# Six residual layers: two attentions, two recurrences, ternary MLP, mixture of experts

A Trainium2 kernel in raw Bass, and a series of changes to it. Each change is traced through the code, then its result is given.

The kernel holds 2048 tokens of width 128 as 16 tiles in `x_tok` and takes them through stages A to F; `run` appends each stage's function to the instruction stream of its engine. Every stage normalises with `ln_dve` and `ln_pool`; where it needs the transposed form, `ln_pe` transposes through banks 6 and 7 and `ln_act`, or in stage E's second norm `e_act` itself, takes the result to `xnT`. Stage A handles tiles in pairs, stage D one batch entry per step, and stage F runs turns of one token chunk for one expert, with four hidden blocks each. The eight PSUM banks, the arena and the rings are reused within and between stages, and counting semaphores order every reuse between engines. The semaphores `a_x`, `d_diag` and `f_left` each begin with one count from a `dve.nop()`, so the waits on them are one above the number of finished instructions they stand for.

## The inputs

The reference program's inputs, by name, type and shape:

~~~text
x: float32 [64, 32, 128]
ctx_1024: float32 [64, 257, 128]
mask_Bx1xSxS2_bk1: bool [64, 1, 32, 257]
L0_xattn_Wk: float32 [128, 128]
L0_xattn_Wv: float32 [128, 128]
L0_xattn_bv: float32 [128]
L0_xattn_Wq: float32 [128, 128]
L0_xattn_bq: float32 [128]
L0_xattn_Wo: float32 [128, 128]
L0_xattn_bo: float32 [128]
L0_attn_w_in: float32 [256, 128]
L0_attn_b_in: float32 [256]
L0_attn_w_dt: float32 [128, 128]
L0_attn_b_dt: float32 [128]
L0_attn_A_log: float32 [128, 16]
L0_attn_w_B: float32 [16, 128]
L0_attn_b_B: float32 [16]
L0_attn_w_C: float32 [16, 128]
L0_attn_b_C: float32 [16]
L0_attn_D: float32 [128]
L0_attn_w_out: float32 [128, 128]
L0_attn_b_out: float32 [128]
L0_attn_gamma: float32 [128]
L0_attn_beta: float32 [128]
L0_ffn_w1: float32 [512, 128]
L0_ffn_conv_w: float32 [512, 1, 3]
L0_ffn_conv_b: float32 [512]
L0_ffn_w2: float32 [128, 512]
L1_xattn_w_q: float32 [128, 128]
L1_xattn_b_q: float32 [128]
L1_xattn_w_k: float32 [128, 128]
L1_xattn_b_k: float32 [128]
L1_xattn_w_v: float32 [128, 128]
L1_xattn_b_v: float32 [128]
L1_xattn_w_o: float32 [128, 128]
L1_xattn_b_o: float32 [128]
L1_attn_xp_mu: float32 [128]
L1_attn_xp_W1: float32 [160, 128]
L1_attn_xp_W2: float32 [128, 160]
L1_attn_x_bias: float32 [5, 128]
L1_attn_r_W: float32 [512, 128]
L1_attn_w_A: float32 [64, 128]
L1_attn_w_B: float32 [512, 64]
L1_attn_w_b: float32 [512]
L1_attn_k_W: float32 [512, 128]
L1_attn_v_W: float32 [128, 128]
L1_attn_g_A: float32 [64, 128]
L1_attn_g_B: float32 [128, 64]
L1_attn_g_b: float32 [128]
L1_attn_bonus: float32 [4, 128]
L1_attn_gn_w: float32 [128]
L1_attn_gn_b: float32 [128]
L1_attn_o_W: float32 [128, 128]
L1_ffn_router_w: float32 [128, 8]
L1_ffn_router_b: float32 [8]
L1_ffn_w1: float32 [8, 128, 1024]
L1_ffn_w2: float32 [8, 512, 128]
~~~

## The kernel

This version passes the check below. Parts that the changes do not touch are left out, as marked.

~~~python
from contextlib import ExitStack
import numpy as np
import concourse.bass as bass
from concourse import mybir
ALU = mybir.AluOpType
ACT = mybir.ActivationFunctionType
AX = mybir.AxisListType
F32 = mybir.dt.float32
BF16 = mybir.dt.bfloat16
U8 = mybir.dt.uint8
P = 128
B, S, D = 64, 32, 128
T = B * S
NT = T // P
CH = 512
NC = T // CH
TPC = CH // P
K2 = 257
K2P = 258
KW = 86
NSTATE = 16
HID = 512
NH, DK = 16, 8
RH = 4
NE = 8
EPS = 1e-5
MAGIC = 1.5 * 2.0 ** 23
NEG = -(2.0 ** 100)
WCOLS = [("wqT", 128), ("wk", 128), ("wvT", 128), ("woT", 128),
# ... lines 30 to 34 left out
VCOLS = [("bq", 1), ("bv", 1), ("bin", 2), ("bdt", 1), ("alog", 16), ("Dskip", 1),
# ... lines 36 to 38 left out
RCOLS = [("bo", 128), ("bout", 128), ("gamma", 128), ("beta", 128), ("xbo", 128),
         ("bB", 16), ("bC", 16), ("rb", 8)]
CCOLS = [("ident", 128), ("headsel", 128), ("negsel", 128), ("levels", 5 * 64), ("expert", 9 * 128), ("evals", 8), ("ones", 32)]
def columns(cols):
    at, out = 0, {}
    for name, n in cols:
        out[name] = (at, n)
        at += n
    return out, at
WAT, WN = columns(WCOLS)
VAT, VN = columns(VCOLS)
RAT, RN = columns(RCOLS)
CAT, CN = columns(CCOLS)
LEVELS = [1, 2, 4, 8, 16]
def shape_constants():
    c = np.zeros((P, CN), np.float32)
    at = lambda n: slice(CAT[n][0], CAT[n][0] + CAT[n][1])
    p = np.arange(P)
    c[:, at("ident")] = np.eye(P)
# ... lines 58 to 67 left out
def build_program(nc, x_d, ctxn_d, ctxT_d, mask_d, w_d, v_d, r_d, c_d, we_d, out_d, stop="F"):
    with ExitStack() as ctx:
        def sb(name, shape, dt=F32):
            return ctx.enter_context(nc.sbuf_tensor(name, shape, dt))
        sems = {}
        def sem(name):
            if name not in sems:
                sems[name] = ctx.enter_context(nc.semaphore(name))
            return sems[name]
        psum = ctx.enter_context(nc.psum_tensor("psum", [P, 8 * CH], F32))
        bank = [psum[:, i * CH:(i + 1) * CH] for i in range(8)]
        def banks(i, n):
            return psum[:, i * CH:(i + n) * CH]
        W = sb("weights", [P, WN])
        V = sb("vectors", [P, VN])
        R = sb("rows", [P, RN])
        C = sb("constants", [P, CN])
        x_tok = sb("x_tok", [P, NT, D])
        xn_tok = sb("xn_tok", [P, NT, D])
        xnT = sb("xnT", [P, T])
# ... lines 88 to 91 left out
        zeros = sb("zeros", [P, CH], BF16)
        neg_half = sb("neg_half", [P, TPC])
        AR = 28800
        arena = sb("arena", [P, AR])
        ring = sb("ring", [P, 4, 4 * 3 * D])
        RING_AT = AR - 4 * 4 * K2P
        ctxT_ring = [arena[:, RING_AT + j * 4 * K2P:RING_AT + (j + 1) * 4 * K2P] for j in range(4)]
        def w(name, lo=0, hi=None, rows=P):
            a, n = WAT[name]
            return W[0:rows, a + lo:a + (n if hi is None else hi)]
        def vec(name, j=0):
            return V[:, VAT[name][0] + j:VAT[name][0] + j + 1]
        def row(name):
            return R[:, RAT[name][0]:RAT[name][0] + RAT[name][1]]
        def const(name, lo=0, hi=None):
            a, n = CAT[name]
            return C[:, a + lo:a + (n if hi is None else hi)]
        ident = const("ident")
        class Room:
            def __init__(self, at=0):
                self.at = at
            def take(self, n, dt=F32):
                words = n if dt == F32 else (n + 1) // 2
                a = arena[:, self.at:self.at + words]
                self.at += words
                assert self.at <= AR, self.at
                return a if dt == F32 else a.bitcast(dt)
        chain = {"dve": 0, "act": 0, "pool": 0}
        def link(eng, name, ins):
            chain[name] += 1
            ins.then_inc(sem(name + "_chain"), 1)
            eng.wait_ge(sem(name + "_chain"), chain[name])
        def ln_dve(dve, k, src, ready):
            for c in range(NC):
                ready(c)
                for t in range(4 * c, 4 * c + 4):
                    ins = dve.bn_stats(ln_st[:, t, :], src[:, t, :])
                link(dve, "dve", ins)
                for t in range(4 * c, 4 * c + 4):
                    ins = dve.bn_aggr(ln_mv[:, t, :], ln_st[:, t, :])
                link(dve, "dve", ins)
                dve.tensor_scalar(ln_var[:, 4 * c:4 * c + 4], ln_mv[:, 4 * c:4 * c + 4, 1], EPS, None,
                                  ALU.add).then_inc(sem("ln_var"), 1)
            for c in range(NC):
                dve.wait_ge(sem("ln_rstd"), NC * k + c + 1)
                for t in range(4 * c, 4 * c + 4):
                    ins = dve.tensor_scalar(xn_tok[:, t, :], src[:, t, :], ln_mv[:, t, 0:1],
                                            ln_rstd[:, t:t + 1], ALU.subtract, ALU.mult)
                ins.then_inc(sem("ln_xn"), 1)
        def ln_pool(pool, k):
            for c in range(NC):
                pool.wait_ge(sem("ln_var"), NC * k + c + 1)
                pool.tensor_tensor(ln_rstd[:, 4 * c:4 * c + 4], ln_var[:, 4 * c:4 * c + 4], neg_half[:, :],
                                   ALU.pow).then_inc(sem("ln_rstd"), 1)
        def ln_pe(pe, k, kt):
            for c in range(NC):
                pe.wait_ge(sem("ln_xn"), NC * k + c + 1)
                if c >= 2:
                    pe.wait_ge(sem("ln_T"), NC * kt + c - 1)
                for t in range(4):
                    ins = pe.transpose(bank[6 + c % 2][:, t * P:(t + 1) * P], xn_tok[:, 4 * c + t, :], ident)
                ins.then_inc(sem("ln_tr"), 1)
        def ln_act(act, kt):
            for c in range(NC):
                act.wait_ge(sem("ln_tr"), NC * kt + c + 1)
                act.activation(xnT[:, c * CH:(c + 1) * CH], bank[6 + c % 2][:, :], ACT.Copy)\
                   .then_inc(sem("ln_T"), 1)
# ... lines 159 to 171 left out
        def a_load(sp, j, g):
            sp.dma_start(a_ctxn[j][0:KW], ctxn_d[bass.ds(g, 1), :, :].rearrange("g p (b k d) -> p (g b) k d", b=4, k=3))\
              .then_inc(sem(f"a_ctx{j}"), 16)
            sp.dma_start(a_ctxT[j], ctxT_d[bass.ds(g, 1), :, :].rearrange("g p k -> p (g k)"))\
              .then_inc(sem(f"a_ctx{j}"), 16)
        def a_sp(sp):
            for j in range(4):
                a_load(sp, j, j)
            with sp.Fori(0, NT // 4 - 1) as r:
                i = r * 4
                for j in range(4):
                    sp.wait_ge(sem("a_pv"), i + j + 1)
                    a_load(sp, j, i + 4 + j)
        def a_pe(pe):
            ln_pe(pe, 0, 0)
            for c in range(NC):
                pe.wait_ge(sem("ln_T"), c + 1)
                pe.matmul(bank[c][:, :], w("wqT"), xnT[:, c * CH:(c + 1) * CH], start=True, stop=True)\
                  .then_inc(sem("a_qproj"), 1)
            pe.wait_ge(sem("a_qT"), NC)
            with pe.Fori(0, NT // 4) as r:
                i = r * 4
                for pair in (0, 2):
                    pe.wait_ge(sem("a_x"), i + pair + 1)
                    for u in (0, 1):
                        pe.matmul(bank[6 + u][:, 0:P], w("wk"), a_qT[:, bass.ds((i + pair + u) * P, P)],
                                  start=True, stop=True).then_inc(sem("a_q"), 1)
                    for u in (0, 1):
                        j = pair + u
                        pe.wait_ge(sem(f"a_ctx{j}"), i * 8 + 32)
                        pe.wait_ge(sem("a_qk"), i + j + 1)
                        for b in range(4):
                            ins = pe.matmul(bank[u][32 * b:32 * b + 32, 0:K2], a_qk[u][:, 32 * b:32 * b + 32],
                                            a_ctxT[j][:, b * K2P:b * K2P + K2], start=True, stop=True)
                        ins.then_inc(sem("a_s"), 1)
                    for u in (0, 1):
                        pe.wait_ge(sem("a_pn"), i + pair + u + 1)
                        for k in range(3):
                            ins = pe.transpose(bank[2 + u][0:KW, k * P:(k + 1) * P],
                                               a_pn[u][:, k * KW:(k + 1) * KW], ident)
                        ins.then_inc(sem("a_t"), 1)
                    for u in (0, 1):
                        j = pair + u
                        pe.wait_ge(sem("a_pT"), i + j + 1)
                        for b in range(4):
                            for k in range(3):
# ... lines 218 to 220 left out
                    for u in (0, 1):
                        pe.wait_ge(sem("a_cx"), i + pair + u + 1)
                        pe.matmul(bank[6 + u][:, P:2 * P], w("wvT"), a_cx[u], start=True, stop=True)\
                          .then_inc(sem("a_v"), 1)
                    for u in (0, 1):
                        pe.wait_ge(sem("a_av"), i + pair + u + 1)
                        pe.matmul(bank[6 + u][:, 2 * P:3 * P], a_av[u], w("woT"), start=True, stop=True)\
                          .then_inc(sem("a_o"), 1)
# ... lines 229 to 241 left out
                    act.wait_ge(sem("a_max"), i + u + 1)
                    act.activation(a_p[u][:, 0:K2], bank[u][:, 0:K2], ACT.Exp, bias=a_nmax[u],
                                   accum_out=a_sum[u]).then_inc(sem("a_exp"), 1)
                for u in (0, 1):
                    act.wait_ge(sem("a_t"), i + u + 1)
                    act.activation(a_pT[u][0:KW], bank[2 + u][0:KW, 0:3 * P].rearrange("p (k n) -> p k n", k=3),
                                   ACT.Copy).then_inc(sem("a_pT"), 1)
                for u in (0, 1):
                    act.wait_ge(sem("a_v"), i + u + 1)
                    act.activation(a_av[u], bank[6 + u][:, P:2 * P], ACT.Identity, bias=vec("bv"))\
                       .then_inc(sem("a_av"), 1)
        def a_pool(pool):
            ln_pool(pool, 0)
        def a_dve(dve):
            dve.wait_ge(sem("x_load"), 16)
            ln_dve(dve, 0, x_tok, lambda c: None)
            for u in (0, 1):
                ins = dve.memset(a_pn[u][:, K2:3 * KW], 0.0)
            link(dve, "dve", ins)
            dve.wait_ge(sem("row_load"), 16)
            link(dve, "dve", dve.tensor_tensor(x_tok[:, :, :], x_tok[:, :, :],
                                               row("bo").unsqueeze(1).broadcast_to([P, NT, D]), ALU.add))
            dve.nop().then_inc(sem("a_x"), 1)
            with dve.Fori(0, NT // 2) as r:
                i = r * 2
                for u in (0, 1):
                    dve.wait_ge(sem("a_s"), i + u + 1)
                    dve.tensor_reduce(a_nmax[u], bank[u][:, 0:K2], AX.X, ALU.max, negate=True)\
                       .then_inc(sem("a_max"), 1)
                for u in (0, 1):
                    dve.wait_ge(sem("a_exp"), i + u + 1)
                    dve.reciprocal(a_rs[u], a_sum[u]).then_inc(sem("a_rs"), 1)
                for u in (0, 1):
                    dve.wait_ge(sem("a_rs"), i + u + 1)
                    dve.tensor_scalar(a_pn[u][:, 0:K2], a_p[u][:, 0:K2], a_rs[u], None, ALU.mult)\
                       .then_inc(sem("a_pn"), 1)
                for u in (0, 1):
                    dve.wait_ge(sem("a_pv"), i + u + 1)
                    dve.tensor_copy(a_cx[u], bank[4 + u][:, 0:P]).then_inc(sem("a_cx"), 1)
                for u in (0, 1):
                    dve.wait_ge(sem("a_o"), i + u + 1)
                    xt = x_tok[:, bass.ds(i + u, 1), :].rearrange("p a d -> p (a d)")
                    dve.tensor_tensor(xt, bank[6 + u][:, 2 * P:3 * P], xt, ALU.add)\
                       .then_inc(sem("a_x"), 1)
        rb_ = Room()
        b_xs, b_z, b_dt, b_dtx, b_y = (rb_.take(T) for _ in range(5))
        b_t1, b_t2 = (rb_.take(T) for _ in range(2))
        b_a = [rb_.take(T) for _ in range(2)]
        HT = T // 2
# ... lines 291 to 296 left out
        def steps(a):
            return a.rearrange("p (b s) -> p b s", s=S)
        def b_pool(pool):
# ... lines 300 to 302 left out
            pool.tensor_tensor(xn_tok[:, :, :], xn_tok[:, :, :],
                               row("bout").unsqueeze(1).broadcast_to([P, NT, D]), ALU.add)\
                .then_inc(sem("b_res"), 1)
            pool.tensor_tensor(x_tok[:, :, :], x_tok[:, :, :],
                               row("beta").unsqueeze(1).broadcast_to([P, NT, D]), ALU.add)\
                .then_inc(sem("b_res"), 1)
# ... lines 309 to 356 left out
                act.activation(b_xs[:, c * CH:(c + 1) * CH], bank[c], ACT.Identity, bias=vec("bin", 0))\
                   .then_inc(sem("b_xs"), 1)
                act.wait_ge(sem("b_zp"), c + 1)
                act.activation(b_z[:, c * CH:(c + 1) * CH], bank[4 + c % 2], ACT.Silu, bias=vec("bin", 1))\
                   .then_inc(sem("b_z"), 1)
            for c in range(NC):
                act.wait_ge(sem("b_relu"), c + 1)
                act.activation(b_t1[:, c * CH:(c + 1) * CH], bank[c], ACT.Abs, bias=vec("bdt"))\
                   .then_inc(sem("b_abs"), 1)
            act.activation(b_aexp, V[:, VAT["alog"][0]:VAT["alog"][0] + NSTATE], ACT.Exp)\
               .then_inc(sem("b_aexp"), 1)
            act.wait_ge(sem("b_abs"), NC)
            link(act, "act", act.activation(b_t2, b_t1, ACT.Exp, scale=-1.0))
            act.activation(b_t1, b_t2, ACT.Ln, bias=1.0).then_inc(sem("b_log1p"), 1)
            act.wait_ge(sem("b_dt"), 1)
            act.wait_ge(sem("b_azero"), 1)
            for n in range(NSTATE):
                if n >= 2:
                    act.wait_ge(sem("b_scan"), 2 * (n - 1))
                act.activation(steps(b_a[n % 2])[:, :, 1:S], steps(b_dt)[:, :, 1:S], ACT.Exp,
                               scale=b_aneg[:, n:n + 1]).then_inc(sem("b_a"), 1)
        def b_dve(dve):
            ln_dve(dve, 1, x_tok, lambda c: dve.wait_ge(sem("a_x"), TPC * (c + 1) + 1))
            for j in range(2):
                ins = dve.memset(steps(b_a[j])[:, :, 0], 0.0)
            ins.then_inc(sem("b_azero"), 1)
            for c in range(NC):
                dve.wait_ge(sem("b_dtp"), c + 1)
                dve.tensor_scalar(b_dt[:, c * CH:(c + 1) * CH], bank[c], vec("bdt"), 0.0, ALU.add, ALU.max)\
                   .then_inc(sem("b_relu"), 1)
            dve.wait_ge(sem("b_aexp"), 1)
            link(dve, "dve", dve.tensor_scalar(b_aneg, b_aexp, -1.0, None, ALU.mult))
            dve.wait_ge(sem("b_log1p"), 1)
            link(dve, "dve", dve.tensor_tensor(b_dt, b_dt, b_t1, ALU.add))
            dve.tensor_tensor(b_dtx, b_dt, b_xs, ALU.mult).then_inc(sem("b_dt"), 1)
            dve.tensor_scalar(b_y, b_xs, vec("Dskip"), None, ALU.mult).then_inc(sem("b_skip"), 1)
            dve.wait_ge(sem("b_dt"), 1)
            dve.wait_ge(sem("row_load"), 16)
            bB, bC = row("bB"), row("bC")
            for n in range(NSTATE):
                for hf in (0, 1):
                    q = 2 * n + hf
                    half = slice(hf * HT, (hf + 1) * HT)
                    dve.wait_ge(sem("b_B"), q + 1)
                    if q >= 2:
# ... lines 402 to 426 left out
            for c in range(NC):
                dve.wait_ge(sem("b_out"), c + 1)
                dve.tensor_tensor(b_pre[:, 4 * c:4 * c + 4, :], bank[c].rearrange("p (t d) -> p t d", d=D),
                                  xn_tok[:, 4 * c:4 * c + 4, :], ALU.add).then_inc(sem("b_pre"), 1)
            ln_dve(dve, 2, b_pre, lambda c: dve.wait_ge(sem("b_pre"), c + 1))
            for c in range(NC):
                tiles = slice(4 * c, 4 * c + 4)
                dve.wait_ge(sem("ln_xn"), 2 * NC + c + 1)
                dve.tensor_tensor(b_pre[:, tiles, :], xn_tok[:, tiles, :],
                                  row("gamma").unsqueeze(1).broadcast_to([P, TPC, D]), ALU.mult)\
                   .then_inc(sem("b_gam"), 1)
            for c in range(NC):
                tiles = slice(4 * c, 4 * c + 4)
                dve.wait_ge(sem("b_gam"), c + 1)
                dve.tensor_tensor(x_tok[:, tiles, :], x_tok[:, tiles, :], b_pre[:, tiles, :], ALU.add)\
                   .then_inc(sem("x_done"), 1)
        rc = Room()
# ... lines 444 to 459 left out
        def quant_scales(dve, at, n, which):
            m, s, d = c_m[:, at:at + n], c_s[:, at:at + n], c_dq[:, at:at + n]
            link(dve, "dve", dve.tensor_scalar(m, m, 1e-5, None, ALU.max))
            link(dve, "dve", dve.reciprocal(s, m))
            dve.tensor_scalar(d, m, 1.0 / 127.0, c_wmean[:, which:which + 1], ALU.mult, ALU.mult)
            link(dve, "dve", dve.tensor_scalar(s, s, 127.0, None, ALU.mult))
        def c_pool(pool):
            ln_pool(pool, 3)
        def c_dve(dve):
# ... lines 469 to 480 left out
            for k, (name, f, q) in enumerate((("w1T", c_w1f, c_w1q), ("w2T", c_w2f, c_w2q))):
                link(dve, "dve", dve.tensor_scalar(f, w(name), c_winv[:, k:k + 1], MAGIC, ALU.mult, ALU.add))
                link(dve, "dve", dve.tensor_scalar(f, f, MAGIC, 1.0, ALU.subtract, ALU.min))
                dve.tensor_scalar(q, f, -1.0, None, ALU.max).then_inc(sem("c_wq"), 1)
            ln_dve(dve, 3, x_tok, lambda c: dve.wait_ge(sem("x_done"), c + 1))
            for c in range(NC):
                tiles = slice(4 * c, 4 * c + 4)
# ... lines 488 to 490 left out
                quant_scales(dve, 4 * c, 4, 0)
                dve.nop().then_inc(sem("c_scale"), 1)
                for t in range(4 * c, 4 * c + 4):
                    ins = dve.tensor_scalar(c_qf[:, t, :], xn_tok[:, t, :], c_s[:, t:t + 1], MAGIC, ALU.mult, ALU.add)
# ... lines 495 to 518 left out
            for g in range(NC):
# ... lines 520 to 524 left out
                quant_scales(dve, NT + 4 * g, 4, 1)
                dve.nop().then_inc(sem("c_scale2"), 1)
                for t in range(4):
                    dve.wait_ge(sem("c_q2f"), 4 * g + t + 1)
# ... lines 529 to 531 left out
                for t in range(4):
                    tt = 4 * g + t
                    dve.wait_ge(sem("c_o"), tt + 1)
                    ins = dve.scalar_tensor_tensor(out=x_tok[:, tt, :], in0=bank[6 + t % 2][:, 0:D],
                                                   scalar=c_dq[:, NT + tt:NT + tt + 1], in1=x_tok[:, tt, :],
                                                   op0=ALU.mult, op1=ALU.add)
                    ins.then_inc(sem("c_x"), 1)
                dve.wait_ge(sem("c_x"), 4 * g + 4)
                dve.nop().then_inc(sem("x_done"), 1)
        def c_pe(pe):
            pe.wait_ge(sem("c_wsum"), 1)
# ... lines 543 to 569 left out
            def to_tokens(tt):
                for j in range(4):
                    ins = pe.transpose(bank[tt % 4][:, j * P:(j + 1) * P], c_hs[j][:, tt * P:(tt + 1) * P], ident)
                ins.then_inc(sem("c_ht"), 1)
# ... lines 574 to 599 left out
            def silu(j):
                act.wait_ge(sem("c_right"), j + 1)
                act.activation(c_hs[j], c_t[j % 2], ACT.Silu).then_inc(sem("c_hs"), 1)
# ... lines 603 to 639 left out
        STEPS = B // 4 - 1
# ... lines 641 to 657 left out
        def d_pool(pool):
            ln_pool(pool, 4)
            pool.wait_ge(sem("ln_xn"), 5 * NC)
            pool.tensor_tensor(x_tok[:, :, :], x_tok[:, :, :],
                               row("xbo").unsqueeze(1).broadcast_to([P, NT, D]), ALU.add)\
                .then_inc(sem("d_xbo"), 1)
            pool.wait_ge(sem("d_qT"), NC)
            def operands(b, j, r):
                pool.wait_ge(sem(f"d_ctx{j}"), r * 80 + 80)
                pool.tensor_tensor(d_qb[j % 2].rearrange("p (h s) -> p h s", h=4),
                                   const("headsel").rearrange("p (h s) -> p h s", h=4),
                                   d_qT[:, bass.ds(b * S, S)].unsqueeze(1).broadcast_to([P, 4, S]),
                                   ALU.mult)
                pool.tensor_copy(d_mb[j % 2][:, 0:K2], d_msk[j][:, 0:K2]).then_inc(sem("d_mb"), 1)
# ... lines 672 to 680 left out
        def d_pe(pe):
# ... lines 682 to 688 left out
            def project_k(b, j, r):
                pe.wait_ge(sem(f"d_ctx{j}"), r * 80 + 80)
                pe.wait_ge(sem("d_v"), b)
                pe.matmul(bank[7][:, 0:K2P], w("xk"), ctxT_ring[j][:, 0:K2P], start=True, stop=True)\
                  .then_inc(sem("d_kp"), 1)
            def project_v(b, j):
                pe.wait_ge(sem("d_kT"), b + 1)
                for k in range(3):
                    ins = pe.matmul(bank[7][0:KW, k * P:(k + 1) * P], ctxT_ring[j][:, k * KW:(k + 1) * KW],
                                    w("xv"), start=True, stop=True)
                ins.then_inc(sem("d_vp"), 1)
            def scores(b, j, half, first=False):
                if half == 0:
                    pe.wait_ge(sem("d_mb"), b + 1)
                if not first:
                    pe.wait_ge(sem("d_exp"), b * 2 - 1 + half)
                for c in (2 * half, 2 * half + 1):
                    rows = slice(32 * c, 32 * c + 32)
                    pe.matmul(bank[c][:, 0:K2], d_qb[j % 2][rows, :], d_kT[j % 2][rows, 0:K2], start=True, stop=False)
                    ins = pe.matmul(bank[c][:, 0:K2], d_neg[rows, :], d_mb[j % 2][rows, 0:K2], start=False, stop=True)
                ins.then_inc(sem("d_s"), 1)
            def transposed(b, j, c):
                if c % 2 == 0:
                    pe.wait_ge(sem("d_pn"), b * 2 + 1 + c // 2)
                if c >= 2:
                    pe.wait_ge(sem("d_pT"), b * 3 + c - 1)
                for k in range(3):
                    ins = pe.transpose(bank[4 + c % 2][0:KW, k * P:(k + 1) * P],
                                       d_p[j % 2][:, c, k * KW:(k + 1) * KW], ident)
                ins.then_inc(sem("d_t"), 1)
            def averages(b, j):
                pe.wait_ge(sem("d_pT"), b * 3 + 3)
                pe.wait_ge(sem("d_pT3"), b + 1)
                pe.wait_ge(sem("d_diag"), b + 1)
                for k in range(3):
                    for c in range(4):
                        ins = pe.matmul(bank[6][32 * c:32 * c + 32, 0:P], d_v[j % 2][0:KW, k, 32 * c:32 * c + 32],
                                        d_pT[0:KW, c, k, :], start=(k == 0), stop=(k == 2))
                ins.then_inc(sem("d_pv"), 1)
            def step(b, j, r, last=False):
                n, jn, rn = b + 1, (j + 1) % 4, r + (j + 1) // 4
                if not last:
                    project_k(n, jn, rn)
                transposed(b, j, 0)
                transposed(b, j, 1)
                if not last:
                    project_v(n, jn)
                transposed(b, j, 2)
                if not last:
                    scores(n, jn, 0)
                transposed(b, j, 3)
                averages(b, j)
                if not last:
                    scores(n, jn, 1)
            project_k(0, 0, 0)
            project_v(0, 0)
# ... lines 745 to 760 left out
            def projections(b, j):
                act.wait_ge(sem("d_kp"), b + 1)
                act.activation(d_kT[j % 2], bank[7][:, 0:K2P], ACT.Identity, bias=vec("xbk")).then_inc(sem("d_kT"), 1)
                act.wait_ge(sem("d_vp"), b + 1)
                act.activation(d_v[j % 2][0:KW], bank[7][0:KW, 0:3 * P].rearrange("p (k n) -> p k n", k=3), ACT.Copy)\
                   .then_inc(sem("d_v"), 1)
            def exps(b, j, half):
                act.wait_ge(sem("d_max"), b * 2 + 1 + half)
                for c in (2 * half, 2 * half + 1):
                    ins = act.activation(d_p[j % 2][:, c, 0:K2], bank[c][:, 0:K2], ACT.Exp,
                                         bias=d_nmax[j % 2][:, c:c + 1], accum_out=d_sum[j % 2][:, c:c + 1])
                ins.then_inc(sem("d_exp"), 1)
# ... lines 773 to 789 left out
        def d_dve(dve):
            ln_dve(dve, 4, x_tok, lambda c: dve.wait_ge(sem("x_done"), NC + c + 1))
            dve.tensor_copy(d_neg, const("negsel")).then_inc(sem("d_neg"), 1)
            for u in range(2):
# ... lines 794 to 799 left out
            def maxima(b, j, half):
                dve.wait_ge(sem("d_s"), b * 2 + 1 + half)
                cs = slice(2 * half, 2 * half + 2)
                dve.tensor_reduce(d_nmax[j % 2][:, cs],
                                  banks(2 * half, 2).rearrange("p (c k) -> p c k", c=2)[:, :, 0:K2],
                                  AX.X, ALU.max, negate=True).then_inc(sem("d_max"), 1)
            def normalised(b, j, half):
                cs = slice(2 * half, 2 * half + 2)
                dve.wait_ge(sem("d_exp"), b * 2 + 1 + half)
                dve.reciprocal(d_rs[j % 2][:, cs], d_sum[j % 2][:, cs]).then_inc(sem("d_rs"), 1)
                dve.wait_ge(sem("d_rs"), b * 2 + 1 + half)
                for c in (2 * half, 2 * half + 1):
                    ins = dve.tensor_scalar(d_p[j % 2][:, c, 0:K2], d_p[j % 2][:, c, 0:K2],
                                            d_rs[j % 2][:, c:c + 1], None, ALU.mult)
                ins.then_inc(sem("d_pn"), 1)
            def step(b, j, last=False):
                for c in range(3):
                    dve.wait_ge(sem("d_t"), b * 4 + c + 1)
                    dve.tensor_copy(d_pT[0:KW, c], bank[4 + c % 2][0:KW, 0:3 * P]
                                    .rearrange("p (k n) -> p k n", k=3)).then_inc(sem("d_pT"), 1)
                if not last:
                    maxima(b + 1, (j + 1) % 4, 0)
                dve.wait_ge(sem("d_pv"), b + 1)
                dve.scalar_tensor_tensor(out=d_tmp, in0=bank[6][:, 0:P], scalar=vec("xbv"), in1=const("headsel"),
                                         op0=ALU.add, op1=ALU.mult).then_inc(sem("d_diag"), 1)
                if not last:
                    maxima(b + 1, (j + 1) % 4, 1)
                    normalised(b + 1, (j + 1) % 4, 0)
                dve.wait_ge(sem("d_diag"), b + 2)
                dve.tensor_reduce(d_aT[:, bass.ds(b * S, S)], d_tmp.rearrange("p (h s) -> p s h", h=4),
                                  AX.X, ALU.add).then_inc(sem("d_aT"), 1)
                if not last:
                    normalised(b + 1, (j + 1) % 4, 1)
            dve.nop().then_inc(sem("d_diag"), 1)
            maxima(0, 0, 0)
            maxima(0, 0, 1)
            normalised(0, 0, 0)
            normalised(0, 0, 1)
            with dve.Fori(0, STEPS) as r:
                for j in range(4):
                    step(r * 4 + j, j)
            for j in range(4):
                step(STEPS * 4 + j, j, last=(j == 3))
            dve.wait_ge(sem("d_xbo"), 1)
            for c in range(NC):
                dve.wait_ge(sem("d_out"), c + 1)
                dve.tensor_tensor(x_tok[:, 4 * c:4 * c + 4, :], bank[c].rearrange("p (t d) -> p t d", d=D),
                                  x_tok[:, 4 * c:4 * c + 4, :], ALU.add).then_inc(sem("x_done"), 1)
        re_ = Room()
        e_r, e_k, e_e = (re_.take(RH * T) for _ in range(3))
        e_vT, e_sg = re_.take(T), re_.take(T)
        flat = ring[:, :, :].rearrange("p a b -> p (a b)")
        e_delta, e_xlA = flat[:, 0:T], flat[:, T:2 * T]
        e_xi = [flat[:, 2 * T + i * CH:2 * T + (i + 1) * CH] for i in range(2)]
        e_tan = [flat[0:64, 2 * T + (2 + i) * CH:2 * T + (3 + i) * CH] for i in range(2)]
        e_xlB = xn_tok[:, :, :].rearrange("p t d -> p (t d)")
# ... lines 856 to 859 left out
        MIX = ("r", "w", "k", "v", "g")
# ... lines 861 to 882 left out
        def chunk(a, c):
            return a[:, c * CH:(c + 1) * CH]
        def head_chunk(a, h, c):
            return a[:, h * T + c * CH:h * T + (c + 1) * CH]
        def sides(a, n):
            return a.rearrange("p (b s n) -> p b s n", s=2, n=n)
# ... lines 889 to 912 left out
            def product(lhsT, rhs, m=P):
                if o[0] >= 6:
                    e, n = out_count[o[0] - 6]
                    pe.wait_ge(sem("e_left_" + e), n)
                ins = pe.matmul(bank[2 + o[0] % 6][0:m, :], lhsT, rhs, start=True, stop=True)
                ins.then_inc(sem("e_out"), 1)
                o[0] += 1
# ... lines 920 to 1050 left out
        def e_dve(dve):
            dve.memset(zeros[:, :], 0.0).then_inc(sem("zeros"), 1)
            ln_dve(dve, 5, x_tok, lambda c: dve.wait_ge(sem("x_done"), 2 * NC + c + 1))
            dve.wait_ge(sem("ln_T"), 4 * NC)
            xs_, ds_ = steps(xnT[:, :]), steps(e_delta)
# ... lines 1056 to 1114 left out
            for c in range(NC):
                dve.tensor_tensor(chunk(e_w, c), bank[4 + c], chunk(e_w, c), ALU.add).then_inc(sem("e_oT"), 1)
            ln_dve(dve, 6, banks(0, 4).rearrange("p (t d) -> p t d", d=D), lambda c: dve.wait_ge(sem("e_ot"), c + 1))
            dve.wait_ge(sem("e_sg"), 1)
            for c in range(NC):
                dve.wait_ge(sem("ln_T"), 4 * NC + c + 1)
                dve.tensor_tensor(chunk(e_w, c), chunk(e_w, c), chunk(e_sg, c), ALU.mult).then_inc(sem("e_gated"), 1)
            for c in range(NC):
                dve.wait_ge(sem("e_proj"), c + 1)
                dve.tensor_tensor(x_tok[:, 4 * c:4 * c + 4, :], bank[c].rearrange("p (t d) -> p t d", d=D),
                                  x_tok[:, 4 * c:4 * c + 4, :], ALU.add).then_inc(sem("x_done"), 1)
        rf = Room()
        f_ind = rf.take(NT * NE).rearrange("p (t e) -> p t e", e=NE)
# ... lines 1128 to 1135 left out
        JOBS = 5
        TURNS = NE // 2
        def over_experts(a):
            return a.unsqueeze(2).broadcast_to([P, NT, NE])
# ... lines 1140 to 1148 left out
        def f_pool(pool):
            ln_pool(pool, 7)
        def f_pe(pe):
            ln_pe(pe, 7, 5)
            for c in range(NC):
                pe.wait_ge(sem("ln_T"), 5 * NC + c + 1)
                for t in range(4):
                    tt = 4 * c + t
                    ins = pe.matmul(bank[0][:, tt * NE:(tt + 1) * NE], xnT[:, tt * P:(tt + 1) * P], w("router"),
                                    start=True, stop=True)
            ins.then_inc(sem("f_logits"), 1)
            for c in range(NC):
                pe.matmul(bank[4 + c], zeros[:, 0:P], zeros[:, :], start=True, stop=False, skip_group_check=True)
            pe.wait_ge(sem("f_ind"), 1)
            for tt in range(NT):
                ins = pe.transpose(banks(0, 4)[0:NE, tt * P:(tt + 1) * P], f_ind[:, tt, :], ident)
            ins.then_inc(sem("f_indp"), 1)
            pe.wait_ge(sem("f_indT"), 1)
            def token_mask(e, c, pair):
                pe.matmul(bank[2 * pair], f_sel[:, bass.ds(e * P, P)], chunk(f_indT, c), start=True, stop=True)\
                  .then_inc(sem("f_bc"), 1)
            def hidden(u, v, c, slot, j, pair):
                m = u * JOBS + 1 + j
                pe.wait_ge(sem("f_left"), m)
                weights = ring[:, slot, :]
                pe.matmul(bank[2 * pair], weights[:, j * P:(j + 1) * P], f_xe[v % 2], start=True, stop=True)\
                  .then_inc(sem("f_A"), 1)
                pe.matmul(bank[2 * pair + 1], weights[:, HID + j * P:HID + (j + 1) * P], f_xe[v % 2],
                          start=True, stop=True).then_inc(sem("f_G"), 1)
            def down(u, c, slot, j, last=False):
                pe.wait_ge(sem("f_left"), u * JOBS + 3 + j)
                for t in range(4):
                    ins = pe.matmul(bank[4 + c][:, t * P:(t + 1) * P], f_h[j][:, t * P:(t + 1) * P],
                                    ring[:, slot, 2 * HID + j * P:2 * HID + (j + 1) * P],
                                    start=False, stop=(j == 3), skip_group_check=True)
                if j == 3:
                    ins.then_inc(sem("f_y"), 1)
            token_mask(0, 0, 0)
            with pe.Fori(0, TURNS) as r:
                for v in range(8):
                    slot, c = v // 4, v % 4
                    u = r * 8 + v
                    pair = lambda j: (v * JOBS + 1 + j) % 2
                    if c == 0:
                        pe.wait_ge(sem(f"f_w{slot}"), r * 16 + 16)
                    pe.wait_ge(sem("f_left"), u * JOBS + 2)
                    hidden(u, v, c, slot, 0, pair(0))
                    for j in range(1, 4):
                        hidden(u, v, c, slot, j, pair(j))
                        down(u, c, slot, j - 1)
                    pe.wait_ge(sem("f_left"), u * JOBS + 5)
                    token_mask(r * 2 + (v + 1) // 4, (c + 1) % 4, pair(4))
                    down(u, c, slot, 3)
        def f_act(act):
            ln_act(act, 5)
            act.wait_ge(sem("f_rel"), 1)
            act.activation(f_ex, f_lg, ACT.Exp).then_inc(sem("f_ex"), 1)
            with act.Fori(0, TURNS * 4) as r:
                for v in range(2):
                    for j in range(4):
                        act.wait_ge(sem("f_A"), r * 8 + 4 * v + j + 1)
                        act.activation(f_sa[j], bank[2 * ((v * JOBS + 1 + j) % 2)], ACT.Silu)\
                           .then_inc(sem("f_sa"), 1)
        def f_dve(dve):
            dve.tensor_copy(f_sel, const("expert")).then_inc(sem("f_sel"), 1)
            link(dve, "dve", dve.memset(f_indT, 0.0))
            ln_dve(dve, 7, x_tok, lambda c: dve.wait_ge(sem("x_done"), 3 * NC + c + 1))
            dve.wait_ge(sem("f_logits"), 1)
            logits = bank[0][:, 0:NT * NE].rearrange("p (t e) -> p t e", e=NE)
            link(dve, "dve", dve.tensor_tensor(f_lg, logits, row("rb").unsqueeze(1).broadcast_to([P, NT, NE]), ALU.add))
            link(dve, "dve", dve.tensor_reduce(f_mx, f_lg, AX.X, ALU.max))
            dve.tensor_tensor(f_lg, f_lg, over_experts(f_mx), ALU.subtract).then_inc(sem("f_rel"), 1)
            dve.wait_ge(sem("f_ex"), 1)
            dve.tensor_reduce(f_se, f_ex, AX.X, ALU.add)
            link(dve, "dve", dve.tensor_reduce(f_top, f_ex, AX.X, ALU.max))
            link(dve, "dve", dve.reciprocal(f_se, f_se))
            link(dve, "dve", dve.tensor_tensor(f_mp, f_top, f_se, ALU.mult))
            link(dve, "dve", dve.tensor_tensor(f_lg, f_ex, over_experts(f_top), ALU.is_equal))
            link(dve, "dve", dve.tensor_tensor(f_lg, f_lg, const("evals").unsqueeze(1).broadcast_to([P, NT, NE]),
                                               ALU.mult))
            link(dve, "dve", dve.tensor_reduce(f_mx, f_lg, AX.X, ALU.max))
            dve.tensor_tensor(f_ind, f_lg, over_experts(f_mx), ALU.is_equal).then_inc(sem("f_ind"), 1)
            dve.wait_ge(sem("f_indp"), 1)
            dve.tensor_copy(f_indT[0:NE, :], banks(0, 4)[0:NE, :]).then_inc(sem("f_indT"), 1)
            def tokens(count, c, v, pair):
                dve.wait_ge(sem("f_bc"), count)
                dve.tensor_tensor(f_xe[v % 2], bank[2 * pair], chunk(xnT, c), ALU.mult).then_inc(sem("f_left"), 1)
            dve.nop().then_inc(sem("f_left"), 1)
            tokens(1, 0, 0, 0)
            with dve.Fori(0, TURNS) as r:
                for v in range(8):
                    u = r * 8 + v
                    for j in range(4):
                        dve.wait_ge(sem("f_G"), u * 4 + j + 1)
                        dve.wait_ge(sem("f_sa"), u * 4 + j + 1)
                        dve.tensor_tensor(f_h[j], bank[2 * ((v * JOBS + 1 + j) % 2) + 1], f_sa[j], ALU.mult)\
                           .then_inc(sem("f_left"), 1)
                    tokens(u + 2, (v + 1) % 4, v + 1, (v * JOBS + 5) % 2)
            dve.wait_ge(sem("f_y"), TURNS * 8)
            for c in range(NC):
                for t in range(4):
                    tt = 4 * c + t
                    ins = dve.scalar_tensor_tensor(out=x_tok[:, tt, :], in0=bank[4 + c][:, t * P:(t + 1) * P],
                                                   scalar=f_mp[:, tt:tt + 1], in1=x_tok[:, tt, :],
                                                   op0=ALU.mult, op1=ALU.add)
                ins.then_inc(sem("x_done"), 1)
        stages = "ABCDEF"[:"ABCDEF".index(stop) + 1]
        programs = {k: v for k, v in locals().items()}
        def run(eng, name):
            for s in stages:
                f = programs.get(f"{s.lower()}_{name}")
                if f is not None:
                    f(eng)
        block = ctx.enter_context(nc.Block())
        @block.sync
        def _(sp):
            sp.dma_start(x_tok[:, :, :], x_d.rearrange("(t p) d -> p t d", p=P)).then_inc(sem("x_load"), 16)
            sp.dma_start(C[:, :], c_d).then_inc(sem("c_load"), 16)
            sp.dma_start(V[:, :], v_d).then_inc(sem("w_load"), 16)
            sp.dma_start(R[:, :], r_d.broadcast_to([P, RN])).then_inc(sem("row_load"), 16)
            sp.dma_start(W[:, 0:512], w_d[:, 0:512]).then_inc(sem("w_load"), 16)
            sp.dma_start(W[:, 512:WN], w_d[:, 512:WN]).then_inc(sem("w_load"), 16)
            run(sp, "sp")
            sp.wait_ge(sem("a_x"), NT + 1)
            sp.wait_ge(sem("x_done"), NC * (len(stages) - 1))
            sp.dma_start(out_d.rearrange("(t p) d -> p t d", p=P), x_tok[:, :, :]).then_inc(sem("stored"), 16)
            sp.wait_ge(sem("stored"), 16)
        @block.tensor
        def _(pe):
            pe.wait_ge(sem("c_load"), 16)
            pe.wait_ge(sem("w_load"), 48)
            run(pe, "pe")
        @block.scalar
        def _(act):
            act.wait_ge(sem("w_load"), 48)
            run(act, "act")
        @block.vector
        def _(dve):
            dve.memset(neg_half[:, :], -0.5).then_inc(sem("half"), 1)
            run(dve, "dve")
        @block.gpsimd
        def _(pool):
            pool.wait_ge(sem("half"), 1)
            run(pool, "pool")
def packed(cols, rows, parts):
    at, n = columns(cols)
    out = np.zeros((rows, n), np.float32)
    for name, a in parts.items():
        lo, k = at[name]
        out[:a.shape[0], lo:lo + k] = a
    assert set(parts) == {c for c, _ in cols}
    return out
def arranged(i):
    g = {k: np.asarray(v) for k, v in i.items()}
    col = lambda a, n=1: a.reshape(n, P).T
    W = packed(WCOLS, P, {
        "wqT": g["L0_xattn_Wq"].T, "wk": g["L0_xattn_Wk"], "wvT": g["L0_xattn_Wv"].T, "woT": g["L0_xattn_Wo"].T,
# ... lines 1306 to 1313 left out
    V = packed(VCOLS, P, {
# ... lines 1315 to 1322 left out
    R = packed(RCOLS, 1, {n: g[k].reshape(1, -1) for n, k in (
# ... lines 1324 to 1335 left out
def kernel(**inputs):
# ... lines 1337 to 1340 left out
    for name, a in arranged(inputs).items():
        a = np.ascontiguousarray(a)
        arrays[f"in_{name}"] = a
        args.append(nc.dram_tensor(f"in_{name}", a.shape, mybir.dt.from_np(a.dtype), kind="ExternalInput").ap())
    args.append(nc.dram_tensor("out", (T, D), F32, kind="ExternalOutput").ap())
# ... lines 1346 to 1349 left out
~~~

## The check

Each version is built for the chip and then run in the instruction-level simulator with its race detector on. The run must end, and the outputs must be finite and agree with the reference within bounds. A version can fail by a data race (a PSUM bank conflict among them), a semaphore race, a deadlock, NaN or inf, wrong values, a read of memory that it has not written, or a refusal by the build. The simulator fills memory that was never written with NaN and refuses most reads of bytes that still belong to an earlier tile.

## Change 1, to the kernel above

~~~diff
--- before.py
+++ after.py
@@ -192,7 +192,7 @@
             with pe.Fori(0, NT // 4) as r:
                 i = r * 4
                 for pair in (0, 2):
-                    pe.wait_ge(sem("a_x"), i + pair + 1)
+                    pe.wait_ge(sem("a_x"), i + pair)
                     for u in (0, 1):
                         pe.matmul(bank[6 + u][:, 0:P], w("wk"), a_qT[:, bass.ds((i + pair + u) * P, P)],
                                   start=True, stop=True).then_inc(sem("a_q"), 1)
@@ -261,7 +261,6 @@
             dve.wait_ge(sem("row_load"), 16)
             link(dve, "dve", dve.tensor_tensor(x_tok[:, :, :], x_tok[:, :, :],
                                                row("bo").unsqueeze(1).broadcast_to([P, NT, D]), ALU.add))
-            dve.nop().then_inc(sem("a_x"), 1)
             with dve.Fori(0, NT // 2) as r:
                 i = r * 2
                 for u in (0, 1):
@@ -376,7 +375,7 @@
                 act.activation(steps(b_a[n % 2])[:, :, 1:S], steps(b_dt)[:, :, 1:S], ACT.Exp,
                                scale=b_aneg[:, n:n + 1]).then_inc(sem("b_a"), 1)
         def b_dve(dve):
-            ln_dve(dve, 1, x_tok, lambda c: dve.wait_ge(sem("a_x"), TPC * (c + 1) + 1))
+            ln_dve(dve, 1, x_tok, lambda c: dve.wait_ge(sem("a_x"), TPC * (c + 1)))
             for j in range(2):
                 ins = dve.memset(steps(b_a[j])[:, :, 0], 0.0)
             ins.then_inc(sem("b_azero"), 1)
@@ -719,7 +718,7 @@
             def averages(b, j):
                 pe.wait_ge(sem("d_pT"), b * 3 + 3)
                 pe.wait_ge(sem("d_pT3"), b + 1)
-                pe.wait_ge(sem("d_diag"), b + 1)
+                pe.wait_ge(sem("d_diag"), b)
                 for k in range(3):
                     for c in range(4):
                         ins = pe.matmul(bank[6][32 * c:32 * c + 32, 0:P], d_v[j % 2][0:KW, k, 32 * c:32 * c + 32],
@@ -825,12 +824,11 @@
                 if not last:
                     maxima(b + 1, (j + 1) % 4, 1)
                     normalised(b + 1, (j + 1) % 4, 0)
-                dve.wait_ge(sem("d_diag"), b + 2)
+                dve.wait_ge(sem("d_diag"), b + 1)
                 dve.tensor_reduce(d_aT[:, bass.ds(b * S, S)], d_tmp.rearrange("p (h s) -> p s h", h=4),
                                   AX.X, ALU.add).then_inc(sem("d_aT"), 1)
                 if not last:
                     normalised(b + 1, (j + 1) % 4, 1)
-            dve.nop().then_inc(sem("d_diag"), 1)
             maxima(0, 0, 0)
             maxima(0, 0, 1)
             normalised(0, 0, 0)
@@ -1169,14 +1167,14 @@
                   .then_inc(sem("f_bc"), 1)
             def hidden(u, v, c, slot, j, pair):
                 m = u * JOBS + 1 + j
-                pe.wait_ge(sem("f_left"), m)
+                pe.wait_ge(sem("f_left"), m - 1)
                 weights = ring[:, slot, :]
                 pe.matmul(bank[2 * pair], weights[:, j * P:(j + 1) * P], f_xe[v % 2], start=True, stop=True)\
                   .then_inc(sem("f_A"), 1)
                 pe.matmul(bank[2 * pair + 1], weights[:, HID + j * P:HID + (j + 1) * P], f_xe[v % 2],
                           start=True, stop=True).then_inc(sem("f_G"), 1)
             def down(u, c, slot, j, last=False):
-                pe.wait_ge(sem("f_left"), u * JOBS + 3 + j)
+                pe.wait_ge(sem("f_left"), u * JOBS + 2 + j)
                 for t in range(4):
                     ins = pe.matmul(bank[4 + c][:, t * P:(t + 1) * P], f_h[j][:, t * P:(t + 1) * P],
                                     ring[:, slot, 2 * HID + j * P:2 * HID + (j + 1) * P],
@@ -1191,12 +1189,12 @@
                     pair = lambda j: (v * JOBS + 1 + j) % 2
                     if c == 0:
                         pe.wait_ge(sem(f"f_w{slot}"), r * 16 + 16)
-                    pe.wait_ge(sem("f_left"), u * JOBS + 2)
+                    pe.wait_ge(sem("f_left"), u * JOBS + 1)
                     hidden(u, v, c, slot, 0, pair(0))
                     for j in range(1, 4):
                         hidden(u, v, c, slot, j, pair(j))
                         down(u, c, slot, j - 1)
-                    pe.wait_ge(sem("f_left"), u * JOBS + 5)
+                    pe.wait_ge(sem("f_left"), u * JOBS + 4)
                     token_mask(r * 2 + (v + 1) // 4, (c + 1) % 4, pair(4))
                     down(u, c, slot, 3)
         def f_act(act):
@@ -1233,7 +1231,6 @@
             def tokens(count, c, v, pair):
                 dve.wait_ge(sem("f_bc"), count)
                 dve.tensor_tensor(f_xe[v % 2], bank[2 * pair], chunk(xnT, c), ALU.mult).then_inc(sem("f_left"), 1)
-            dve.nop().then_inc(sem("f_left"), 1)
             tokens(1, 0, 0, 0)
             with dve.Fori(0, TURNS) as r:
                 for v in range(8):
@@ -1269,7 +1266,7 @@
             sp.dma_start(W[:, 0:512], w_d[:, 0:512]).then_inc(sem("w_load"), 16)
             sp.dma_start(W[:, 512:WN], w_d[:, 512:WN]).then_inc(sem("w_load"), 16)
             run(sp, "sp")
-            sp.wait_ge(sem("a_x"), NT + 1)
+            sp.wait_ge(sem("a_x"), NT)
             sp.wait_ge(sem("x_done"), NC * (len(stages) - 1))
             sp.dma_start(out_d.rearrange("(t p) d -> p t d", p=P), x_tok[:, :, :]).then_inc(sem("stored"), 16)
             sp.wait_ge(sem("stored"), 16)
~~~

The change removes the three `dve.nop()` increments that start `a_x`, `d_diag` and `f_left` at one, and lowers waits on these semaphores by one. Two things are to be checked: whether every wait on `a_x`, `d_diag` and `f_left` still names the instruction it named before, and whether the first passes, whose waits now ask for zero, are ordered behind earlier users of their PSUM banks.

In `a_dve` the add of tile t now takes `a_x` to t + 1. `i + pair` therefore asks for every earlier pair's adds, `TPC * (c + 1)` for tiles 0 to 4c + 3, and `NT` for all 16. Step b's `d_tmp` instruction takes `d_diag` to b + 1, which the reduction awaits; `averages` awaits b, the step before. For turn u of stage F, `tokens` gives `f_left` 5u + 1 and the product into `f_h[j]` gives 5u + 2 + j. The loop awaits 5u + 1 and 5u + 4, `down` 5u + 2 + j, `hidden` 5u + j. Counts and waits fell together, so each wait names the same instruction.

On the first passes, `a_pe` has already awaited `ln_T` up to 4, so `ln_act` has read banks 6 and 7. `averages(0, 0)` still awaits three `d_pT` copies, which stand behind the removed nop's position in VectorE's strict FIFO queue, so that nop ordered nothing more. The first `hidden` writes banks 2 and 3 after `f_indT`, the copy that read banks 0 to 3.

Verdict: it passes the check.

Result: the version passed the check.

## Change 2, to the kernel above

~~~diff
--- before.py
+++ after.py
@@ -376,7 +376,7 @@
                 act.activation(steps(b_a[n % 2])[:, :, 1:S], steps(b_dt)[:, :, 1:S], ACT.Exp,
                                scale=b_aneg[:, n:n + 1]).then_inc(sem("b_a"), 1)
         def b_dve(dve):
-            ln_dve(dve, 1, x_tok, lambda c: dve.wait_ge(sem("a_x"), TPC * (c + 1) + 1))
+            ln_dve(dve, 1, x_tok, lambda c: dve.wait_ge(sem("a_x"), TPC * (c + 1)))
             for j in range(2):
                 ins = dve.memset(steps(b_a[j])[:, :, 0], 0.0)
             ins.then_inc(sem("b_azero"), 1)
@@ -719,7 +719,7 @@
             def averages(b, j):
                 pe.wait_ge(sem("d_pT"), b * 3 + 3)
                 pe.wait_ge(sem("d_pT3"), b + 1)
-                pe.wait_ge(sem("d_diag"), b + 1)
+                pe.wait_ge(sem("d_diag"), b)
                 for k in range(3):
                     for c in range(4):
                         ins = pe.matmul(bank[6][32 * c:32 * c + 32, 0:P], d_v[j % 2][0:KW, k, 32 * c:32 * c + 32],
~~~

The change lowers by one the `a_x` count awaited before each chunk in `b_dve` and the `d_diag` count awaited in `averages`, leaving the increments as they are. Two things are to be checked: whether the `bn_stats` reads of `x_tok` come after the last residual add has completed, and whether `averages` writes `bank[6]` only after the previous step's `d_tmp` instruction has read it.

The nop and 16 adds take `a_x` to 17, so chunk 3's wait at 16 is met with tile 15's add possibly unfinished. That add and `bn_stats` share the VectorE queue. Only chunk 3 reads tile 15, and before it `ln_dve` runs three chunks, each with two `link` waits on instructions issued after the add. The Trainium skill's VectorE page says that a semaphore or one intervening instruction removes a same-engine stale read; both are here. Tiles 0 to 11 are added before the last two loop trips, whose `a_rs` waits follow them. The reads are ordered.

With the nop counted, `d_diag` at b covers the `d_tmp` instructions of steps 0 to b - 2 only. `averages` also awaits `d_pT` at `b * 3 + 3`, the third copy of VectorE's step b. Before that copy, VectorE in step b - 1 waited for `d_diag` at b + 1, which is the nop plus b finished `d_tmp` instructions. Step b - 1's read of `bank[6]` is therefore over when `averages` writes. Step 0 has no predecessor.

Verdict: it passes the check.

Result: the version passed the check.

## Change 3, on top of change 1

~~~diff
--- before.py
+++ after.py
@@ -261,6 +261,7 @@
             dve.wait_ge(sem("row_load"), 16)
             link(dve, "dve", dve.tensor_tensor(x_tok[:, :, :], x_tok[:, :, :],
                                                row("bo").unsqueeze(1).broadcast_to([P, NT, D]), ALU.add))
+            dve.nop().then_inc(sem("a_x"), 1)
             with dve.Fori(0, NT // 2) as r:
                 i = r * 2
                 for u in (0, 1):
~~~

The change puts back a `dve.nop()` that increments `a_x` once before the loop in `a_dve`, while the waits on `a_x` keep their counts. Two things are to be checked: whether the `wk` matmuls write `bank[6 + u]` only after the previous pair's residual adds have read it, and whether `ln_dve` in `b_dve` reads `x_tok` only after its final add has completed.

In the version it starts from, only adds raise `a_x`, and `pe.wait_ge(sem("a_x"), i + pair)` asks for all adds of earlier pairs. The nop now supplies one of those counts. In the first trip with `pair` = 2, the count 2 is reached by the nop and tile 0's add. Tile 1's add waits on `a_o` for the `woT` matmul that PE issued just before, and then reads `bank[6 + u][:, 2 * P:3 * P]` with `u` = 1, which is bank 7.

PE passes its wait and issues two `wk` matmuls, first into bank 6, whose reader has finished, then into columns 0 to 127 of bank 7. The columns differ from the add's, but the Trainium skill's PSUM page makes any TensorE write and VectorE access of one bank and quadrant at one time a collision. Nothing orders this pair, so it is a race, and a real one on the chip.

In `b_dve`, the count 16 leaves tile 15's add out, but six `link` waits on later VectorE instructions precede its `bn_stats`. That place holds.

Verdict: it fails with a data race.

Result: the version failed with a data race.

~~~text
PsumBankConflict: PSUM bank conflict (core 0): DVE READ(psum) and the earlier PE WRITE(psum) both use PSUM bank 7, partitions 0-31, and nothing orders them: the earlier instruction is PE instruction #66 and engine DVE is only synchronized with PE instructions through #64. Two engines may not access one 2048-byte PSUM bank within the same 32-partition quadrant at the same time, reads included and whether or not their bytes overlap (here partitions 0-127 on PE and 0-127 on DVE): the bank is one single-ported RAM per partition and the hardware does not arbitrate. On trn2 the NEFF runs to completion and NRT reports TRAINIUM_NC_ERROR_TYPE_PSUM_COLLISION (NRT_EXEC_COMPLETED_WITH_ERR, code 1004), a colliding read can return corrupted data and a colliding Activation or DVE write is mostly dropped; measured for every pairing of a PE write, an Activation read or write and a DVE read or write in one block, clean across quadrants and across banks. Order the two with a semaphore wait, or put them on different banks. (neuron-cc's scheduler fences such pairs, in a pass concourse does not run; Tile serializes the accesses to each PSUM bank.)
[cut]
~~~
